# A change to a kernel

A Trainium2 kernel in raw Bass. Each change is traced through the code before it is run; then its result is given, and at the end why.

## The inputs

The reference program's inputs, by name, type and shape:

~~~text
L0_attn_query: float32 [2, 512, 256]
L0_attn_w_q: float32 [256, 2048]
L0_attn_b_q: float32 [2048]
L0_attn_w_k: float32 [256, 2048]
L0_attn_b_k: float32 [2048]
L0_attn_w_v: float32 [256, 2048]
L0_attn_b_v: float32 [2048]
L0_attn_w_o: float32 [2048, 256]
L0_attn_b_o: float32 [256]
L0_ffn_wg_router: float32 [32, 256]
L0_ffn_w_gate: float32 [32, 256, 176]
L0_ffn_w_up: float32 [32, 256, 176]
L0_ffn_w_down: float32 [32, 176, 256]
L0_ffn_ws_gate: float32 [256, 352]
L0_ffn_ws_up: float32 [256, 352]
L0_ffn_ws_down: float32 [352, 256]
L0_c: float32 [2, 256]
L0_wmod: float32 [256, 1536]
L1_attn_Wq: float32 [192, 256]
L1_attn_Wk: float32 [192, 256]
L1_attn_Wv: float32 [384, 256]
L1_attn_Wa: float32 [6, 256]
L1_attn_Wb: float32 [6, 256]
L1_attn_A_log: float32 [6]
L1_attn_dt_bias: float32 [6]
L1_attn_conv_q_w: float32 [192, 1, 4]
L1_attn_conv_k_w: float32 [192, 1, 4]
L1_attn_conv_v_w: float32 [384, 1, 4]
L1_attn_Wg: float32 [384, 256]
L1_attn_norm_w: float32 [64]
L1_attn_Wo: float32 [256, 384]
L1_ffn_gate_w: float32 [32, 256]
L1_ffn_w_gate_up: float32 [32, 256, 352]
L1_ffn_w_down: float32 [32, 176, 256]
L1_ffn_ws_gate_up: float32 [256, 704]
L1_ffn_ws_down: float32 [352, 256]
L1_c: float32 [2, 256]
L1_wmod: float32 [256, 1536]
~~~

## The kernel

This version passes the check below. Parts that the changes do not touch are left out, as marked.

~~~python
from contextlib import ExitStack, contextmanager
import numpy as np
import concourse.bass as bass
import concourse.mybir as mybir
F32 = mybir.dt.float32
BF16 = mybir.dt.bfloat16
F16 = mybir.dt.float16
I32 = mybir.dt.int32
ALU = mybir.AluOpType
ACT = mybir.ActivationFunctionType
X = mybir.AxisListType.X
P = 128
B, T, D = 2, 512, 256
TOK = B * T
NT = TOK // P
TB = T // P
KT = D // P
NMOD = 6 * D
HEADS, HD = 16, 128
SCALE = float(HD) ** -0.5
E, TOPK, F = 32, 6, 176
FH = F // 2
# ... lines 23 to 30 left out
SB = SLOTS // P
DH, DK, DV = 6, 32, 64
QKV = DH * (2 * DK + DV)
CH = 96
NCH = QKV // CH
TAPS = 4
LEVELS = [2, 4, 8, 16, 32, 64]
NEG = -1.0e30
CF = {}
# ... lines 40 to 44 left out
CF_W = _at
# ... lines 46 to 50 left out
CB_W = _at
def constants():
    i = np.arange(P)
    cf = np.zeros((P, CF_W), np.float32)
# ... lines 55 to 66 left out
    cb = np.zeros((P, CB_W), np.float32)
# ... lines 68 to 76 left out
def stage(nc, *names, gathers=0):
    NAMES["stage"] = NAMES.get("stage", 0) + 1
    guards = [nc.semaphore(f"{n}_s{NAMES['stage']}") for n in names]
    sems = [g.__enter__() for g in guards]
    SEMS.append((gathers, guards, sems))
    yield sems
def renew(nc):
    with nc.Block() as block:
        @block.sync
        def _(sp):
            for n, _, sems in SEMS:
                for s in sems[n:]:
                    sp.sem_clear(s)
    for n, guards, _ in reversed(SEMS):
# ... lines 91 to 93 left out
class Steps:
    def __init__(self, engine, sem, base=0):
        self.engine, self.sem, self.base, self.n = engine, sem, base, 0
    def __call__(self, ins):
        ins.then_inc(self.sem, 1)
        self.n += 1
        self.engine.wait_ge(self.sem, self.base + self.n)
NAMES = {}
# ... lines 102 to 170 stand in the diff
        self.nc, self.k, self.layer, self.shift, self.banks = nc, k, layer, shift, banks
        self.moments, self.root, self.shaped, self.scaled, self.hT_full, self.hT_used = sems
        self.st = ctx.enter_context(sbuf(nc, "st", [P, NT, 6], F32))
        self.mv = ctx.enter_context(sbuf(nc, "mv", [P, NT, 2], F32))
        self.rt = ctx.enter_context(sbuf(nc, "rt", [P, NT], F32))
    def vector_moments(self, step, half):
# ... lines 177 to 185 left out
    def scalar_root(self, act, half):
        s = slice(half * TB, (half + 1) * TB)
        act.wait_ge(self.moments, half + 1)
        self.nc.scalar.activation(self.rt[:, s], self.rt[:, s], ACT.Sqrt).then_inc(self.root, 1)
    def vector_scale(self, dve, step, half):
# ... lines 191 to 195 left out
        for t in tiles:
            last = v.tensor_scalar(k.h[:, t], k.x[:, t], self.mv[:, t, 0:1], self.rt[:, t:t + 1],
                                   ALU.subtract, ALU.mult)
            if t % 2:
                step(last)
                for u in (t - 1, t):
                    v.tensor_tensor(k.h[:, u], k.h[:, u], k.mod[:, self.layer, half, (self.shift + 1) * D:
                                                                (self.shift + 2) * D], ALU.mult).then_inc(self.shaped, 1)
    def gpsimd_shift(self, pool, half):
        k = self.k
        for t in range(half * TB, (half + 1) * TB):
            pool.wait_ge(self.shaped, t + 1)
            self.nc.gpsimd.tensor_tensor(k.h[:, t], k.h[:, t], k.mod[:, self.layer, half, self.shift * D:
                                                                     (self.shift + 1) * D], ALU.add
                                         ).then_inc(self.scaled, 1)
    def tensor_transpose(self, pe, half):
        if half:
            pe.wait_ge(self.hT_used, KT)
        for kt in range(KT):
# ... lines 215 to 217 left out
                    pe.wait_ge(self.scaled, t + 1)
                last = self.nc.tensor.transpose(self.k.ps[:, self.banks[kt], q * P:(q + 1) * P],
                                                self.k.h[:, t, kt * P:(kt + 1) * P], self.k.identf)
            last.then_inc(self.hT_full, 1)
    def scalar_evacuate(self, act, half):
        for kt in range(KT):
# ... lines 224 to 254 stand in the diff
    with stage(nc, *names) as sems, ExitStack() as ctx:
        (w0_in, w1_in, bias_in, pj0_full, pj1_full, pj0_used, pj1_used, s_full, max_done, p_done, sums_inv,
         p_scaled, t0_full, t1_full, t0_used, t1_used, o_full, o_used) = sems
        w_in = [w0_in, w1_in]
        pj_full, pj_used = [pj0_full, pj1_full], [pj0_used, pj1_used]
        def sb(name, shape, dt=F32):
            return ctx.enter_context(sbuf(nc, name, shape, dt))
# ... lines 262 to 275 left out
        with nc.Block() as block:
            @block.sync
            def _(sp):
                sp.dma_start(bias[:], k.ins["b_qkv"]).then_inc(bias_in, 16)
                for h in range(2):
                    sp.dma_start(w[:, h], k.ins["w_qkv"][h]).then_inc(w_in[h], 16)
                def load(h, slot):
                    sp.wait_ge(pj_full[1], 3 * (h - 1))
                    sp.dma_start(w[:, slot], k.ins["w_qkv"][bass.ds(h, 1)].rearrange("o p a b c -> (o p) a b c")
                                 ).then_inc(w_in[slot], 16)
# ... lines 286 to 289 left out
            def _(pe):
                pe.wait_ge(bias_in, 16)
                fill = [0, 0]
                def project(h, slot, parts, banks=(0, 1)):
                    if "q" in parts:
                        pe.wait_ge(w_in[slot], 8 * (h - slot) + 16)
# ... lines 296 to 384 left out
            def _(dve):
# ... lines 386 to 391 left out
                def maxima(h, b):
                    u = 2 * h + b
                    for n, tiles in enumerate(s_banks):
                        dve.wait_ge(s_full, 3 * u + n + 1)
                        for q, col in tiles:
                            last = nc.vector.tensor_reduce(nmax[:, b, q:q + 1], k.ps[:, S0 + n, col:col + (q + 1) * P],
                                                           axis=X, op=ALU.max, negate=True)
# ... lines 399 to 429 left out
            def _(pool):
                def scale(h, b):
# ... lines 432 to 440 left out
            def _(act):
# ... lines 442 to 494 left out
class AttentionOut:
    NAMES = ["b_in", "y_full", "y_used"]
    def __init__(self, nc, k, ctx, sems, attn, wo):
        self.nc, self.k, self.attn, self.wo = nc, k, attn, wo
        self.b_in, self.y_full, self.y_used = sems
        self.bo = ctx.enter_context(sbuf(nc, "bo", [P, D], F32))
        self.y = ctx.enter_context(sbuf(nc, "y", [P, 2, D], F32))
# ... lines 502 to 513 left out
    def vector_tile(self, dve, step, t, bank):
        v, k, y = self.nc.vector, self.k, self.y[:, t % 2]
        if t == 0:
            dve.wait_ge(self.b_in, 16)
        dve.wait_ge(self.y_full, t + 1)
        step(v.tensor_tensor(y, k.ps[:, bank, 0:D], self.bo[:], ALU.add))
        dve.sem_inc(self.y_used, 1)
        step(v.tensor_tensor(y, y, k.mod[:, 0, t // TB, 2 * D:3 * D], ALU.mult))
        step(v.tensor_tensor(k.x[:, t], k.x[:, t], y, ALU.add))
# ... lines 523 to 530 left out
class DeltaOut:
    NAMES = ["w_in", "n_in", "sq_done", "sum_done", "root_done", "w_done", "og_done", "t_full", "t_used", "y_full",
             "y_used"]
    NJ = DH * DV // P
    def __init__(self, nc, k, ctx, sems, gate, o_all):
        self.nc, self.k, self.gate, self.o_all = nc, k, gate, o_all
# ... lines 537 to 556 left out
    def vector_before(self, dve, step, half):
# ... lines 558 to 563 left out
        step(v.tensor_reduce(ms, self.sq[:, half * TB:(half + 1) * TB].rearrange("p t (h d) -> p t h d", d=DV),
                             axis=X, op=ALU.add))
# ... lines 566 to 582 left out
    def transpose(self, pe, t):
        pe.wait_ge(self.og_done, t + 1)
        if t >= 2:
            pe.wait_ge(self.t_used, t - 1)
        for j in range(self.NJ):
            last = self.nc.tensor.transpose(self.k.ps[:, 2 + t % 2, j * P:(j + 1) * P],
                                            self.o_all[:, t, j * P:(j + 1) * P], self.k.identf)
        last.then_inc(self.t_full, 1)
# ... lines 591 to 603 left out
    def vector_tile(self, dve, step, t, bank):
        v, k, y = self.nc.vector, self.k, self.y[:, t % 2]
        dve.wait_ge(self.y_full, t + 1)
        step(v.tensor_tensor(y, k.ps[:, bank, 0:D], k.mod[:, 1, t // TB, 2 * D:3 * D], ALU.mult))
        dve.sem_inc(self.y_used, 1)
        step(v.tensor_tensor(k.x[:, t], k.x[:, t], y, ALU.add))
def route_stage(nc, k, n, h_dram, Residual, *residual_buffers):
# ... lines 611 to 616 left out
    with stage(nc, *names) as sems, stage(nc, *Norm.NAMES) as norm_sems, \
# ... lines 618 to 628 left out
        rep = sb("rep", [P, NT, E + 2])
# ... lines 630 to 646 left out
        gate = sb("sgate", [P, 2, T])
# ... lines 648 to 650 left out
        before, ones = k.cb[:, slice(*CB["before"])], k.cb[:, slice(*CB["ones"])]
        LOGITS, TABLE, GUB, YB = 0, 1, 2, 6
        units = [(half, c, at, w) for half in range(2) for c, (at, w) in enumerate(FS_CHUNKS)]
        norm = Norm(nc, k, ctx, norm_sems, n, 3, (LOGITS, TABLE))
        residual = Residual(nc, k, ctx, residual_sems, *residual_buffers)
        with nc.Block() as block:
            @block.sync
            def _(sp):
                residual.sync_loads(sp)
                sp.dma_start(wr[:], k.ins[f"router{n}"]).then_inc(w_in, 16)
                sp.dma_start(wgu[:], k.ins[f"ws_gu{n}"]).then_inc(ws_in, 16)
                for c, (at, w) in enumerate(FS_CHUNKS):
                    sp.dma_start(wd[0:w, c], k.ins[f"ws_down{n}"][at:at + w, :]).then_inc(ws_in, 16)
                sp.wait_ge(norm.scaled, NT)
                sp.dma_start(h_dram.rearrange("(t p) d -> p t d", p=P), k.h[:]).then_inc(h_out, 16)
                sp.wait_ge(h_out, 16)
            @block.tensor
            def _(pe):
# ... lines 669 to 724 left out
            def _(act):
# ... lines 726 to 751 left out
                for t in range(NT):
# ... lines 753 to 755 left out
                    nc.scalar.activation(rhs[:, t % HOTS], hot_a[:, t % HOTS], ACT.Copy,
                                         scale=k.cf[:, CF["token"][0] + t:CF["token"][0] + t + 1]).then_inc(rhs_done, 1)
            @block.gpsimd
            def _(pool):
                residual.gpsimd_before(pool)
                norm.gpsimd_shift(pool, 0)
                norm.gpsimd_shift(pool, 1)
                for m, (half, c, at, w) in enumerate(units):
                    pool.wait_ge(gate_done, m + 1)
                    nc.gpsimd.tensor_tensor(ac[0:w, c, half * T:(half + 1) * T], gate[0:w, m % 2], up[0:w, m % 2],
                                            ALU.mult).then_inc(act_done, 1)
            @block.vector
            def _(dve):
# ... lines 769 to 781 left out
                if n == 1:
                    step(v.tensor_reduce(gx[:, :, 0:GROUPS], lg[:].rearrange("p t (g e) -> p t g e", g=GROUPS),
                                         axis=X, op=ALU.max))
# ... lines 785 to 854 left out
def expert_stage(nc, k, n, h_dram, y_dram):
# ... lines 856 to 859 left out
    XS = min(2, GU)
    WS = 4
    nb = -(-cap // P)
    rows = min(cap, P)
# ... lines 864 to 867 left out
    with stage(nc, *names, gathers=2) as sems, ExitStack() as ctx:
        (x0_in, x1_in, w0_in, w1_in, w2_in, w3_in, ids_done, xT0_full, xT1_full, xT0_used, xT1_used, gu_full,
         gate_done, act_done, y_full, y_done, y0_out, y1_out, zero_done, zero_out, ids_seen) = sems
        w_in, x_in, y_out = [w0_in, w1_in, w2_in, w3_in], [x0_in, x1_in], [y0_out, y1_out]
# ... lines 872 to 876 left out
        ids = sb("ids", [P, XS, SB], I32)
        xe = sb("xe", [P, XS, SB, D])
        xT = sb("xT", [P, XS, KT, SLOTS])
        gate = sb("gate", [FH, 2, cap])
# ... lines 881 to 884 left out
        with nc.Block() as block:
            @block.sync
            def _(sp):
# ... lines 888 to 899 left out
            def _(pool):
                nc.gpsimd.memset(zero[:], 0.0).then_inc(zero_done, 1)
                def gather(g, slot):
                    nc.gpsimd.tensor_copy(ids[:, slot], k.table[:, bass.ds(g * SB, SB)]).then_inc(ids_done, 1)
                    pool.wait_ge(ids_done, g + 1)
                    pool.sem_inc(ids_seen, 1)
                    for s in range(SB):
                        nc.gpsimd.indirect_dma_start(
                            out=xe[:, slot, s], out_offset=None, in_=h_dram,
                            in_offset=bass.IndirectOffsetOnAxis(ap=ids[:, slot, s:s + 1], axis=0),
                        ).then_inc(x_in[slot], 16)
# ... lines 911 to 917 left out
            def _(pe):
                def transpose(turn, j):
                    g, slot = turn * GU + j, j % XS
                    pe.wait_ge(x_in[slot], turn * (16 * SB * GU // XS) + 16 * SB * (j // XS + 1))
                    for kt in range(KT):
                        pe.wait_ge(xT_used[kt], g + 1)
                        for s in range(SB):
                            last = nc.tensor.transpose(k.ps[:, XT + kt, s * P:(s + 1) * P],
                                                       xe[:, slot, s, kt * P:(kt + 1) * P], k.identf)
                        last.then_inc(xT_full[kt], 1)
                def gate_up(turn, i):
                    g, slot, col = turn * GU + i // per, (i // per) % XS, (i % per) * cap
                    pe.wait_ge(w_in[i % WS], turn * (32 * U // WS) + 32 * (i // WS + 1))
# ... lines 931 to 970 left out
            def _(act):
                def output(turn, i):
# ... lines 973 to 977 left out
                    nc.scalar.copy(yf, pf[:, 0:nb * D]).then_inc(y_done, 1)
                    act.wait_ge(y_done, e + 2)
                    act.dma_start(y_dram[bass.ds(e * cap, cap), :].rearrange("(s p) d -> p s d", p=rows),
                                  ye[0:rows, slot]).then_inc(y_out[slot], 16)
                act.wait_ge(zero_done, 1)
                act.dma_start(y_dram[E * cap:E * cap + 1, :], zero[:]).then_inc(zero_out, 16)
                act.sem_inc(xT_used[1], 1)
                act.sem_inc(y_done, 1)
                for s in y_out:
                    act.sem_inc(s, 16)
                def slots_on_chip(turn, j):
                    act.wait_ge(xT_full[1], turn * GU + j + 1)
                    nc.scalar.copy(xT[:, j % XS, 1], k.ps[:, XT + 1, 0:SLOTS]).then_inc(xT_used[1], 1)
                def gate_of(turn, i):
                    act.wait_ge(gu_full, turn * U + i + 1)
                    nc.scalar.activation(gate[:], k.ps[0:FH, GUB:GUB + 2, 0:cap], ACT.Silu).then_inc(gate_done, 1)
                def step(turn, i, last):
                    if per == 1 and not (last and i + 2 >= U):
                        slots_on_chip(turn, i + 2)
                    if per > 1 and i == U - 1 and not last:
                        slots_on_chip(turn, GU)
                    if not (last and i == U - 1):
                        gate_of(turn, i + 1)
                    output(turn, i)
# ... lines 1002 to 1013 left out
            def _(dve):
                dve.sem_inc(xT_used[0], 1)
                dve.sem_inc(act_done, 1)
# ... lines 1017 to 1023 left out
                def step(turn, i, last):
                    if per == 1 and not (last and i + 2 >= U):
                        slots_on_chip(turn, i + 2)
                    if per > 1 and i == U - 1 and not last:
                        slots_on_chip(turn, GU)
                    if not (last and i == U - 1):
                        act_of(turn, i + 1)
                for j in range(XS):
                    slots_on_chip(0, j)
                act_of(0, 0)
                with dve.Fori(0, turns - 1) as turn:
                    for i in range(U):
# ... lines 1036 to 1098 stand in the diff
            return ctx.enter_context(sbuf(nc, name, shape, dt))
        NGAB = DH * DV + 2 * DH
        wq = sb("wq", [P, KT, QKV])
        wg = sb("wg", [P, KT, NGAB])
        cw = sb("cw", [CH, NCH, TAPS])
        al = sb("al", [P, 2, DH])
        cv = sb("cv", [CH, 2, T])
        ab = sb("ab", [P, NT, 2 * DH])
        xa = sb("xa", [P, NT, DH])
        u = sb("u", [P, NT, DH])
        s = sb("s", [P, NT, DH])
        s2 = sb("s2", [P, NT, DH])
        pl = sb("pl", [P, NT, DH])
        sq = sb("sq", [P, NT, 2 * DH * DK])
# ... lines 1113 to 1118 stand in the diff
                sp.dma_start(wg[:], k.ins["w_gab"]).then_inc(w_in, 16)
                sp.dma_start(wq[:], k.ins["w_qkv1"]).then_inc(w_in, 16)
                sp.dma_start(cw[:], k.ins["conv"]).then_inc(v_in, 16)
                sp.dma_start(al[:, 0], k.ins["A_log"].partition_broadcast(P)).then_inc(v_in, 16)
# ... lines 1123 to 1136 stand in the diff
                        last = nc.tensor.matmul(k.ps[0:CH, XB + m % 2, :], wq[:, kt, c * CH:(c + 1) * CH],
                                                k.hT[:, kt, b * T:(b + 1) * T], start=kt == 0, stop=kt == KT - 1)
                    last.then_inc(x_full[m % 2], 1)
                def transpose(m):
                    pe.wait_ge(conv_done, m + 1)
                    if m >= 2:
                        pe.wait_ge(t_used, m - 1)
                    for q in range(TB):
# ... lines 1145 to 1163 stand in the diff
                nc.tensor.matmul(k.ps[:, CUM, 0:n], k.cf[:, slice(*CF["upto"])], gf, start=True, stop=True)
# ... lines 1165 to 1184 stand in the diff
                act.wait_ge(sq_done, 1)
                nc.scalar.activation(ss[:], ss[:], ACT.Sqrt).then_inc(root_done, 1)
                act.wait_ge(cum_full, 1)
                n = NT * DH
                nc.scalar.activation(cum[:].rearrange("p a t h -> p (a t h)"), k.ps[:, CUM, 0:2 * n], ACT.Exp)
                nc.scalar.activation(tot[:].rearrange("p t h -> p (t h)"), k.ps[0:DK, CUM, 2 * n:3 * n],
                                     ACT.Exp).then_inc(cum_done, 1)
            @block.vector
# ... lines 1193 to 1210 stand in the diff
                        if back < TAPS - 1:
                            step(ins)
# ... lines 1213 to 1218 stand in the diff
                step(v.tensor_tensor(s[:], s[:], u[:], ALU.mult))
                step(v.tensor_tensor(s2[:], s[:], s[:], ALU.mult))
                step(v.tensor_scalar(pl[:], s2[:], 1.0 / 17, None, ALU.mult))
                for d in (15, 13, 11, 9, 7, 5, 3):
                    step(v.scalar_tensor_tensor(pl[:], pl[:], 1.0 / d, s2[:], ALU.add, ALU.mult))
                step(v.scalar_tensor_tensor(pl[:], pl[:], 1.0, s[:], ALU.add, ALU.mult))
                step(v.tensor_scalar(xa[:], xa[:], 0.0, None, ALU.max))
                step(v.scalar_tensor_tensor(xa[:], pl[:], 2.0, xa[:], ALU.mult, ALU.add))
                v.scalar_tensor_tensor(g[:], xa[:], -1.0, al[:, 0].unsqueeze(1).broadcast_to([P, NT, DH]),
                                       ALU.mult, ALU.mult).then_inc(g_done, 1)
                dve.wait_ge(t_used, B * NCH)
# ... lines 1230 to 1244 left out
def delta_stage(nc, k, qkv, g, scl, tot, o_all):
# ... lines 1246 to 1254 left out
    with stage(nc, *names) as sems, ExitStack() as ctx:
        per = len(names) // B
        (l_full, l_used, r_full, r_used, prep_done, decay_done, y_done, lev_done, pool_step, s_step, s_zero) = (
            [sems[b * per + i] for b in range(B)] for i in range(per))
# ... lines 1259 to 1288 left out
        with nc.Block() as block:
            @block.gpsimd
            def _(pool):
# ... lines 1292 to 1294 left out
                def prepare(c, b):
# ... lines 1296 to 1308 left out
                    scaled(wr[b][:, :, DV:], k_at, DK, SKBG).then_inc(prep_done[b], 1)
# ... lines 1310 to 1334 left out
            def _(pe):
# ... lines 1336 to 1437 left out
            def _(act):
# ... lines 1439 to 1441 left out
                def right(c, b, i, out, src):
                    act.wait_ge(r_full[b], c * NRF + i + 1)
                    nc.scalar.activation(out, src, ACT.Copy).then_inc(r_used[b], 1)
                for b in range(B):
                    act.sem_inc(l_used[b], 1)
                    act.sem_inc(r_used[b], 1)
# ... lines 1448 to 1467 left out
            def _(dve):
                v = nc.vector
                with dve.Fori(0, TB) as c:
                    for b in range(B):
                        dve.wait_ge(l_used[b], c * NLF + 1)
                        gt = g[:, bass.ds(c + b * TB, 1)].rearrange("p o h -> p (o h)").unsqueeze(2)
                        v.tensor_tensor(gs[b], k.cf[:, slice(*CF["after"])].unsqueeze(1).broadcast_to([P, DH, P]),
                                        gt.broadcast_to([P, DH, P]), ALU.mult).then_inc(decay_done[b], 1)
# ... lines 1476 to 1494 left out
                    for b in range(B):
# ... lines 1496 to 1500 left out
                        v.tensor_tensor(state[b][:], state[b][:],
                                        k.ps[0:DK, bank(b, 1), 0:DH * DV].rearrange("p (h d) -> p h d", d=DV),
                                        ALU.add).then_inc(r_used[b], 1)
class Kernel:
    pass
def build(nc, ins, out):
# ... lines 1507 to 1509 left out
    k.ins = ins
    ctx = ExitStack()
    with ctx:
        def sb(name, shape, dt=F32):
            return ctx.enter_context(sbuf(nc, name, shape, dt))
        k.ps = ctx.enter_context(nc.psum_tensor("ps", [P, 8, 512], F32))
        k.x = sb("x", [P, NT, D])
        k.h = sb("h", [P, NT, D])
        k.hT = sb("hT", [P, KT, TOK])
        k.mod = sb("mod", [P, 2, B, NMOD])
        k.cf = sb("cf", [P, CF_W])
        k.cb = sb("cb", [P, CB_W], BF16)
        k.identf = k.cf[:, slice(*CF["ident"])]
        k.identb = k.cb[:, slice(*CB["ident"])]
        k.future = k.cb[:, slice(*CB["future"])]
        k.sh = sb("sh", [P, NT, D])
        k.slot = sb("slot", [P, NT, TOPK], I32)
        k.wk = sb("wk", [P, NT, TOPK])
        k.table = sb("table", [P, E * CAP[0] // P], I32)
# ... lines 1529 to 1536 stand in the diff
            with nc.Block() as block:
                @block.sync
                def _(sp):
                    sp.dma_start(wo[:], ins["w_o"]).then_inc(k.wo_in, 16)
# ... lines 1541 to 1549 stand in the diff
            gate = buf("gate_act", [P, NT, DH * DV])
            g = buf("g", [P, NT, DH])
            tot = buf("tot", [DK, NT, DH])
# ... lines 1553 to 1563 stand in the diff
    def rows(m, p=P):
        return np.ascontiguousarray(m.reshape(m.shape[0] // p, p, *m.shape[1:]).swapaxes(0, 1))
    o = {}
    o["cf"], o["cb"] = constants()
    o["x"] = rows(g["L0_attn_query"].reshape(TOK, D))
    for n in (0, 1):
        o[f"c{n}"] = rows(g[f"L{n}_c"].T)
        o[f"wmod{n}"] = rows(g[f"L{n}_wmod"])
    qkv = np.stack([g[f"L0_attn_w_{c}"].reshape(KT, P, HEADS, HD) for c in "qkv"])
# ... lines 1573 to 1594 left out
def kernel(**inputs):
# ... lines 1596 to 1599 left out
    ins = {n[3:]: nc.dram_tensor(n, v.shape, mybir.dt.from_np(v.dtype), kind="ExternalInput").ap()
# ... lines 1601 to 1606 left out
~~~

## The check

Each version is built for the chip and then run in the instruction-level simulator with its race detector on. The run must end, and the outputs must be finite and agree with the reference within bounds. A version can fail by a data race, a semaphore race, a deadlock, NaN or inf, wrong values, a read of memory that it has not written, or a refusal by the build. The simulator fills memory that was never written with NaN and refuses most reads of bytes that still belong to an earlier tile.

## Change 1, to the kernel above

~~~diff
--- before.py
+++ after.py
@@ -102,69 +102,50 @@
 def sbuf(nc, name, shape, dt=F32):
     NAMES[name] = NAMES.get(name, -1) + 1
     return nc.sbuf_tensor(f"{name}_{NAMES[name]}" if NAMES[name] else name, shape, dt)
-def load_stage(nc, k):
-    with stage(nc, "const_in", "c_in", "silu_done", "rep_done", "rows_full", "rows_used", "dve_step") as (
-            const_in, c_in, silu_done, rep_done, rows_full, rows_used, dve_step), ExitStack() as ctx:
-        ct = ctx.enter_context(sbuf(nc, "ct", [P, 2, KT, B], F32))
-        cs = ctx.enter_context(sbuf(nc, "cs", [P, 2, KT, B], F32))
-        rep = ctx.enter_context(sbuf(nc, "rep", [P, 2 * KT * B, P], F32))
-        wm = ctx.enter_context(sbuf(nc, "wm", [P, 2, KT, NMOD], F32))
-        sign = ctx.enter_context(sbuf(nc, "sign", [P, 2, B, D], F32))
-        with nc.Block() as block:
-            @block.sync
-            def _(sp):
-                for l in range(2):
-                    sp.dma_start(ct[:, l], k.ins[f"c{l}"]).then_inc(c_in, 16)
-                sp.dma_start(k.cf[:], k.ins["cf"]).then_inc(const_in, 16)
-                sp.dma_start(k.cb[:], k.ins["cb"]).then_inc(const_in, 16)
-                sp.dma_start(k.x[:], k.ins["x"]).then_inc(const_in, 16)
-                sp.wait_ge(const_in, 48)
-            @block.scalar
-            def _(act):
-                for l in range(2):
-                    act.dma_start(wm[:, l], k.ins[f"wmod{l}"]).then_inc(c_in, 16)
-                act.wait_ge(c_in, 64)
-                nc.scalar.activation(cs[:], ct[:], ACT.Silu).then_inc(silu_done, 1)
-            @block.tensor
-            def _(pe):
-                pe.wait_ge(rep_done, 1)
-                pe.wait_ge(c_in, 64)
-                n = 0
-                for l in range(2):
-                    for b in range(B):
-                        for c in range(3):
-                            if n >= 8:
-                                pe.wait_ge(rows_used, n - 7)
-                            for kt in range(KT):
-                                last = nc.tensor.matmul(k.ps[:, n % 8, :], rep[:, (l * KT + kt) * B + b, :],
-                                                        wm[:, l, kt, 512 * c:512 * c + 512],
-                                                        start=kt == 0, stop=kt == KT - 1)
-                            last.then_inc(rows_full, 1)
-                            n += 1
-            @block.vector
-            def _(dve):
-                step = Steps(dve, dve_step)
-                dve.wait_ge(silu_done, 1)
-                nc.vector.tensor_copy(rep[:], cs[:].rearrange("p l k b -> p (l k b)").unsqueeze(2)
-                                      .broadcast_to([P, 2 * KT * B, P])).then_inc(rep_done, 1)
-                n = 0
-                for l in range(2):
-                    for b in range(B):
-                        for c in range(3):
-                            dve.wait_ge(rows_full, n + 1)
-                            nc.vector.tensor_copy(k.mod[:, l, b, 512 * c:512 * c + 512],
-                                                  k.ps[:, n % 8, :]).then_inc(rows_used, 1)
-                            n += 1
-                dve.wait_ge(rows_used, n)
-                m = k.mod[:].rearrange("p l b (s d) -> p (l b) s d", d=D)
-                for s in (1, 4):
-                    step(nc.vector.tensor_scalar_add(m[:, :, s, :], m[:, :, s, :], 1.0))
-                sg = sign[:].rearrange("p l b d -> p (l b) d")
-                for s in (2, 5):
-                    step(nc.vector.tensor_scalar(sg, m[:, :, s, :], 0.0, 2.0, ALU.is_ge, ALU.mult))
-                    step(nc.vector.tensor_scalar_add(sg, sg, -1.0))
-                    step(nc.vector.tensor_tensor(m[:, :, s, :], m[:, :, s, :], sg, ALU.mult))
-                    step(nc.vector.scalar_tensor_tensor(m[:, :, s, :], m[:, :, s, :], 0.25, sg, ALU.max, ALU.mult))
+class Modulation:
+    NAMES = ["c_in", "silu_done", "rep_done", "rows_full", "rows_used"]
+    FILLS = [(b, c) for b in range(B) for c in range(NMOD // 512)]
+    def __init__(self, nc, k, ctx, sems, layer):
+        self.nc, self.k, self.layer = nc, k, layer
+        self.c_in, self.silu_done, self.rep_done, self.rows_full, self.rows_used = sems
+        self.ct = ctx.enter_context(sbuf(nc, "ct", [P, KT, B], F32))
+        self.rep = ctx.enter_context(sbuf(nc, "rep", [P, KT * B, P], F32))
+        self.wm = ctx.enter_context(sbuf(nc, "wm", [P, KT, NMOD], F32))
+        self.sign = ctx.enter_context(sbuf(nc, "sign", [P, B, 2, D], F32))
+    def scalar_loads(self, act):
+        act.dma_start(self.ct[:], self.k.ins[f"c{self.layer}"]).then_inc(self.c_in, 16)
+        act.dma_start(self.wm[:], self.k.ins[f"wmod{self.layer}"]).then_inc(self.c_in, 16)
+    def scalar_silu(self, act):
+        act.wait_ge(self.c_in, 32)
+        self.nc.scalar.activation(self.ct[:], self.ct[:], ACT.Silu).then_inc(self.silu_done, 1)
+    def vector_repeat(self, dve):
+        dve.wait_ge(self.silu_done, 1)
+        self.nc.vector.tensor_copy(self.rep[:], self.ct[:].rearrange("p k b -> p (k b)").unsqueeze(2)
+                                   .broadcast_to([P, KT * B, P])).then_inc(self.rep_done, 1)
+    def tensor_rows(self, pe):
+        pe.wait_ge(self.c_in, 32)
+        pe.wait_ge(self.rep_done, 1)
+        for n, (b, c) in enumerate(self.FILLS):
+            for kt in range(KT):
+                last = self.nc.tensor.matmul(self.k.ps[:, n, :], self.rep[:, kt * B + b, :],
+                                             self.wm[:, kt, 512 * c:512 * c + 512], start=kt == 0, stop=kt == KT - 1)
+            last.then_inc(self.rows_full, 1)
+    def scalar_rows(self, act):
+        for n, (b, c) in enumerate(self.FILLS):
+            act.wait_ge(self.rows_full, n + 1)
+            self.nc.scalar.copy(self.k.mod[:, self.layer, b, 512 * c:512 * c + 512],
+                                self.k.ps[:, n, :]).then_inc(self.rows_used, 1)
+    def vector_scales(self, dve, step):
+        dve.wait_ge(self.rows_used, len(self.FILLS))
+        m = self.k.mod[:, self.layer].rearrange("p b (s d) -> p b s d", d=D)[:, :, 1:5:3]
+        step(self.nc.vector.tensor_scalar_add(m, m, 1.0))
+    def vector_gates(self, step):
+        v, sg = self.nc.vector, self.sign[:]
+        m = self.k.mod[:, self.layer].rearrange("p b (s d) -> p b s d", d=D)[:, :, 2:6:3]
+        step(v.tensor_scalar(sg, m, 0.0, 2.0, ALU.is_ge, ALU.mult))
+        step(v.tensor_scalar_add(sg, sg, -1.0))
+        step(v.tensor_tensor(m, m, sg, ALU.mult))
+        step(v.scalar_tensor_tensor(m, m, 0.25, sg, ALU.max, ALU.mult))
 class Norm:
     NAMES = ["moments", "root", "shaped", "scaled", "hT_full", "hT_used"]
     def __init__(self, nc, k, ctx, sems, layer, shift, banks):
@@ -224,31 +205,47 @@
             act.wait_ge(self.hT_full, half * KT + kt + 1)
             self.nc.scalar.copy(self.k.hT[:, kt, half * T:(half + 1) * T],
                                 self.k.ps[:, self.banks[kt], :]).then_inc(self.hT_used, 1)
-def norm_stage(nc, k, layer, shift):
-    with stage(nc, "dve_step", *Norm.NAMES) as (dve_step, *sems), ExitStack() as ctx:
-        norm = Norm(nc, k, ctx, sems, layer, shift, (0, 1))
+def first_stage(nc, k):
+    with stage(nc, "x_in", "const_in", "dve_step") as (x_in, const_in, dve_step), \
+            stage(nc, *Modulation.NAMES) as mod_sems, stage(nc, *Norm.NAMES) as norm_sems, ExitStack() as ctx:
+        mod = Modulation(nc, k, ctx, mod_sems, 0)
+        norm = Norm(nc, k, ctx, norm_sems, 0, 0, (6, 7))
         with nc.Block() as block:
+            @block.sync
+            def _(sp):
+                sp.dma_start(k.x[:], k.ins["x"]).then_inc(x_in, 16)
+                sp.dma_start(k.cf[:], k.ins["cf"]).then_inc(const_in, 16)
+                sp.dma_start(k.cb[:], k.ins["cb"]).then_inc(const_in, 16)
+            @block.scalar
+            def _(act):
+                mod.scalar_loads(act)
+                mod.scalar_silu(act)
+                for half in range(2):
+                    norm.scalar_root(act, half)
+                mod.scalar_rows(act)
+                for half in range(2):
+                    norm.scalar_evacuate(act, half)
+            @block.tensor
+            def _(pe):
+                mod.tensor_rows(pe)
+                pe.wait_ge(const_in, 32)
+                for half in range(2):
+                    norm.tensor_transpose(pe, half)
             @block.vector
             def _(dve):
                 step = Steps(dve, dve_step)
-                for half in range(2):
-                    norm.vector_moments(step, half)
+                dve.wait_ge(x_in, 16)
+                norm.vector_moments(step, 0)
+                mod.vector_repeat(dve)
+                norm.vector_moments(step, 1)
+                mod.vector_scales(dve, step)
                 for half in range(2):
                     norm.vector_scale(dve, step, half)
+                mod.vector_gates(step)
             @block.gpsimd
             def _(pool):
                 for half in range(2):
                     norm.gpsimd_shift(pool, half)
-            @block.scalar
-            def _(act):
-                for half in range(2):
-                    norm.scalar_root(act, half)
-                for half in range(2):
-                    norm.scalar_evacuate(act, half)
-            @block.tensor
-            def _(pe):
-                for half in range(2):
-                    norm.tensor_transpose(pe, half)
 def attention_stage(nc, k, attn):
     names = ["w0_in", "w1_in", "bias_in", "pj0_full", "pj1_full", "pj0_used", "pj1_used", "s_full", "max_done",
              "p_done", "sums_inv", "p_scaled", "t0_full", "t1_full", "t0_used", "t1_used", "o_full", "o_used"]
@@ -1036,63 +1033,59 @@
                         step(turn, i, False)
                 for i in range(U):
                     step(turns - 1, i, True)
-def combine_stage(nc, k, n, y_dram, out=None):
-    with stage(nc, "g0_in", "g1_in", "ids_done", "ids_seen", "tile_done", "dve_step", "out_done", gathers=2) as (
-            g0_in, g1_in, ids_done, ids_seen, tile_done, dve_step, out_done), ExitStack() as ctx:
-        g_in = [g0_in, g1_in]
-        ids = ctx.enter_context(sbuf(nc, "cids", [P, 2, TOPK], I32))
-        rows = ctx.enter_context(sbuf(nc, "rows", [P, 2, TOPK, D], F32))
-        acc = ctx.enter_context(sbuf(nc, "acc", [P, 2, D], F32))
-        STEPS = TOPK + 1
+class Combine:
+    NAMES = ["g0_in", "g1_in", "g2_in", "g3_in", "tile_done"]
+    BUFS = 4
+    def __init__(self, nc, k, ctx, sems, n, y_dram):
+        self.nc, self.k, self.n, self.y_dram = nc, k, n, y_dram
+        self.g_in, self.tile_done = sems[:self.BUFS], sems[self.BUFS]
+        self.rows = ctx.enter_context(sbuf(nc, "rows", [P, self.BUFS, TOPK, D], F32))
+        self.acc = ctx.enter_context(sbuf(nc, "acc", [P, 2, D], F32))
+    def gpsimd_tile(self, pool, t):
+        if t >= self.BUFS:
+            pool.wait_ge(self.tile_done, t - self.BUFS + 1)
+        for c in range(TOPK):
+            self.nc.gpsimd.indirect_dma_start(
+                out=self.rows[:, t % self.BUFS, c], out_offset=None, in_=self.y_dram,
+                in_offset=bass.IndirectOffsetOnAxis(ap=self.k.slot[:, t, c:c + 1], axis=0),
+            ).then_inc(self.g_in[t % self.BUFS], 16)
+    def vector_tile(self, dve, step, t):
+        v, k, acc = self.nc.vector, self.k, self.acc[:, t % 2]
+        dve.wait_ge(self.g_in[t % self.BUFS], 16 * TOPK * (t // self.BUFS + 1))
+        for c in range(TOPK):
+            step(v.scalar_tensor_tensor(acc, self.rows[:, t % self.BUFS, c], k.wk[:, t, c:c + 1],
+                                        k.sh[:, t] if c == 0 else acc, ALU.mult, ALU.add))
+        step(v.tensor_tensor(acc, acc, k.mod[:, self.n, t // TB, 5 * D:6 * D], ALU.mult))
+        step(v.tensor_tensor(k.x[:, t], k.x[:, t], acc, ALU.add))
+        dve.sem_inc(self.tile_done, 1)
+def last_stage(nc, k, y_dram, out):
+    with stage(nc, *Combine.NAMES, gathers=Combine.BUFS) as sems, stage(nc, "dve_step", "out_done") as (
+            dve_step, out_done), ExitStack() as ctx:
+        combine = Combine(nc, k, ctx, sems, 1, y_dram)
         with nc.Block() as block:
             @block.gpsimd
             def _(pool):
-                def gather(t, slot):
-                    nc.gpsimd.tensor_copy(ids[:, slot], k.slot[:, bass.ds(t, 1)].rearrange("p o c -> p (o c)")
-                                          ).then_inc(ids_done, 1)
-                    pool.wait_ge(ids_done, t + 1)
-                    pool.sem_inc(ids_seen, 1)
-                    for c in range(TOPK):
-                        nc.gpsimd.indirect_dma_start(
-                            out=rows[:, slot, c], out_offset=None, in_=y_dram,
-                            in_offset=bass.IndirectOffsetOnAxis(ap=ids[:, slot, c:c + 1], axis=0),
-                        ).then_inc(g_in[slot], 16)
-                for t in range(2):
-                    gather(t, t)
-                with pool.Fori(1, NT // 2) as turn:
-                    for s in range(2):
-                        pool.wait_ge(tile_done, 2 * turn + s - 1)
-                        gather(2 * turn + s, s)
+                for t in range(NT):
+                    combine.gpsimd_tile(pool, t)
             @block.vector
             def _(dve):
-                v = nc.vector
-                for b in range(B):
-                    with dve.Fori(0, TB // 2) as turn:
-                        for s in range(2):
-                            t = turn * 2 + (b * TB + s)
-                            dve.wait_ge(g_in[s], turn * (16 * TOPK) + 16 * TOPK * (b * TB // 2 + 1))
-                            step = Steps(dve, dve_step, t * STEPS)
-                            x = k.x[:, bass.ds(t, 1)].rearrange("p o d -> p (o d)")
-                            sh = k.sh[:, bass.ds(t, 1)].rearrange("p o d -> p (o d)")
-                            for c in range(TOPK):
-                                step(v.scalar_tensor_tensor(
-                                    acc[:, s], rows[:, s, c], k.wk[:, bass.ds(t, 1), c].rearrange("p o -> p o"),
-                                    sh if c == 0 else acc[:, s], ALU.mult, ALU.add))
-                            step(v.tensor_tensor(acc[:, s], acc[:, s], k.mod[:, n, b, 5 * D:6 * D], ALU.mult))
-                            v.tensor_tensor(x, x, acc[:, s], ALU.add).then_inc(tile_done, 1)
+                step = Steps(dve, dve_step)
+                for t in range(NT):
+                    combine.vector_tile(dve, step, t)
             @block.sync
             def _(sp):
-                if out is not None:
-                    sp.wait_ge(tile_done, NT)
-                    sp.dma_start(out, k.x[:]).then_inc(out_done, 16)
-                    sp.wait_ge(out_done, 16)
+                for t in range(NT):
+                    sp.wait_ge(combine.tile_done, t + 1)
+                    sp.dma_start(out[:, t], k.x[:, t]).then_inc(out_done, 16)
+                sp.wait_ge(out_done, 16 * NT)
 SK, SKB, SQ, SQG, SKBG, SKE, SVB = range(7)
-def delta_project_stage(nc, k, qkv, gate, g, scl, tot):
-    names = ["w_in", "v_in", "ab_full", "x0_full", "x1_full", "x0_used", "x1_used", "conv_done", "t_full", "t_used",
+def delta_project_stage(nc, k, y_dram, qkv, gate, g, scl, tot):
+    names = ["w_in", "v_in", "ab_full", "x0_full", "x1_full", "x0_used", "x1_used", "tap_done", "conv_done", "t_full", "t_used",
              "gate_full", "gate_used", "abs_done", "exp_done", "sig_done", "sq_done", "root_done", "g_done",
              "cum_full", "cum_done", "dve_step"]
-    with stage(nc, *names) as sems, ExitStack() as ctx:
-        (w_in, v_in, ab_full, x0_full, x1_full, x0_used, x1_used, conv_done, t_full, t_used, gate_full, gate_used,
+    with stage(nc, *names) as sems, stage(nc, *Combine.NAMES, gathers=Combine.BUFS) as combine_sems, \
+            stage(nc, *Modulation.NAMES) as mod_sems, stage(nc, *Norm.NAMES) as norm_sems, ExitStack() as ctx:
+        (w_in, v_in, ab_full, x0_full, x1_full, x0_used, x1_used, tap_done, conv_done, t_full, t_used, gate_full, gate_used,
          abs_done, exp_done, sig_done, sq_done, root_done, g_done, cum_full, cum_done, dve_step) = sems
         x_full, x_used = [x0_full, x1_full], [x0_used, x1_used]
         def sb(name, shape, dt=F32):
@@ -1113,6 +1106,9 @@
         ss = sb("ss", [P, NT, 2 * DH])
         cum = sb("cum", [P, 2, NT, DH])
         XB, TBK, GB, AB, CUM = 0, 2, 4, 6, 7
+        combine = Combine(nc, k, ctx, combine_sems, 0, y_dram)
+        mod = Modulation(nc, k, ctx, mod_sems, 1)
+        norm = Norm(nc, k, ctx, norm_sems, 1, 0, (AB, CUM))
         with nc.Block() as block:
             @block.sync
             def _(sp):
@@ -1123,14 +1119,8 @@
                 sp.dma_start(al[:, 1], k.ins["dt_bias"].partition_broadcast(P)).then_inc(v_in, 16)
             @block.tensor
             def _(pe):
-                pe.wait_ge(w_in, 32)
-                for t in range(NT):
-                    for kt in range(KT):
-                        last = nc.tensor.matmul(k.ps[:, AB, t * 2 * DH:(t + 1) * 2 * DH], k.hT[:, kt, t * P:(t + 1) * P],
-                                                wg[:, kt, DH * DV:], start=kt == 0, stop=kt == KT - 1)
-                last.then_inc(ab_full, 1)
                 def project(m):
-                    c, b = divmod(m, B)
+                    b, c = divmod(m, NCH)
                     if m >= 2:
                         pe.wait_ge(x_used[m % 2], m // 2)
                     for kt in range(KT):
@@ -1145,19 +1135,34 @@
                         last = nc.tensor.transpose(k.ps[:, TBK + m % 2, q * CH:(q + 1) * CH], cv[:, m % 2, q * P:(q + 1) * P],
                                                    k.identf[0:CH, 0:CH])
                     last.then_inc(t_full, 1)
-                project(0)
-                for m in range(1, B * NCH):
-                    project(m)
-                    if m % 2:
-                        t = m // 2
-                        if t >= 2:
-                            pe.wait_ge(gate_used, t - 1)
-                        for kt in range(KT):
-                            last = nc.tensor.matmul(k.ps[:, GB + t % 2, 0:DH * DV], k.hT[:, kt, t * P:(t + 1) * P],
-                                                    wg[:, kt, 0:DH * DV], start=kt == 0, stop=kt == KT - 1)
-                        last.then_inc(gate_full, 1)
-                    transpose(m - 1)
-                transpose(B * NCH - 1)
+                def gates(t):
+                    if t >= 2:
+                        pe.wait_ge(gate_used, t - 1)
+                    for kt in range(KT):
+                        last = nc.tensor.matmul(k.ps[:, GB + t % 2, 0:DH * DV], k.hT[:, kt, t * P:(t + 1) * P],
+                                                wg[:, kt, 0:DH * DV], start=kt == 0, stop=kt == KT - 1)
+                    last.then_inc(gate_full, 1)
+                mod.tensor_rows(pe)
+                pe.wait_ge(w_in, 32)
+                for half in range(2):
+                    norm.tensor_transpose(pe, half)
+                    pe.wait_ge(norm.hT_used, KT * (half + 1))
+                    if half == 0:
+                        pe.wait_ge(mod.rows_used, len(mod.FILLS))
+                    if half == 1:
+                        for t in range(NT):
+                            for kt in range(KT):
+                                last = nc.tensor.matmul(k.ps[:, AB, t * 2 * DH:(t + 1) * 2 * DH],
+                                                        k.hT[:, kt, t * P:(t + 1) * P], wg[:, kt, DH * DV:],
+                                                        start=kt == 0, stop=kt == KT - 1)
+                        last.then_inc(ab_full, 1)
+                    for m in range(half * NCH, (half + 1) * NCH):
+                        project(m)
+                        if m % 2:
+                            gates(m // 2)
+                        if m > half * NCH:
+                            transpose(m - 1)
+                    transpose((half + 1) * NCH - 1)
                 pe.wait_ge(g_done, 1)
                 gf = g[:].rearrange("p t h -> p (t h)")
                 n = NT * DH
@@ -1165,20 +1170,46 @@
                 nc.tensor.matmul(k.ps[:, CUM, n:2 * n], k.cf[:, slice(*CF["after"])], gf, start=True, stop=True)
                 nc.tensor.matmul(k.ps[0:DK, CUM, 2 * n:3 * n], k.cf[:, slice(*CF["ones"])], gf,
                                  start=True, stop=True).then_inc(cum_full, 1)
+            @block.gpsimd
+            def _(pool):
+                for t in range(NT):
+                    combine.gpsimd_tile(pool, t)
+                    if t == TB + 1:
+                        norm.gpsimd_shift(pool, 0)
+                norm.gpsimd_shift(pool, 1)
             @block.scalar
             def _(act):
-                for m in range(B * NCH):
-                    c, b = divmod(m, B)
+                def first_tap(m):
+                    b, c = divmod(m, NCH)
+                    act.wait_ge(x_full[m % 2], m // 2 + 1)
+                    if m >= 2:
+                        act.wait_ge(t_full, m - 1)
+                    nc.scalar.activation(cv[:, m % 2], k.ps[0:CH, XB + m % 2, :], ACT.Copy,
+                                         scale=cw[:, c, TAPS - 1:TAPS]).then_inc(tap_done, 1)
+                def convolved(m):
+                    b, c = divmod(m, NCH)
                     act.wait_ge(t_full, m + 1)
                     nc.scalar.activation(qkv[:, b * TB:(b + 1) * TB, c * CH:(c + 1) * CH],
                                          k.ps[:, TBK + m % 2, 0:TB * CH].rearrange("p (t c) -> p t c", c=CH),
                                          ACT.Silu).then_inc(t_used, 1)
-                    if m % 2:
-                        t = m // 2
-                        act.wait_ge(gate_full, t + 1)
-                        nc.scalar.activation(gate[:, t], k.ps[:, GB + t % 2, 0:DH * DV], ACT.Silu).then_inc(gate_used, 1)
+                mod.scalar_loads(act)
+                mod.scalar_silu(act)
+                mod.scalar_rows(act)
+                act.wait_ge(v_in, 48)
+                for half in range(2):
+                    norm.scalar_root(act, half)
+                    norm.scalar_evacuate(act, half)
+                    for m in range(half * NCH, (half + 1) * NCH):
+                        first_tap(m)
+                        if m % 2:
+                            t = m // 2
+                            act.wait_ge(gate_full, t + 1)
+                            nc.scalar.activation(gate[:, t], k.ps[:, GB + t % 2, 0:DH * DV], ACT.Silu
+                                                 ).then_inc(gate_used, 1)
+                        if m > half * NCH:
+                            convolved(m - 1)
+                    convolved((half + 1) * NCH - 1)
                 act.wait_ge(abs_done, 1)
-                act.wait_ge(v_in, 48)
                 nc.scalar.activation(al[:, 0], al[:, 0], ACT.Exp)
                 nc.scalar.activation(u[:], u[:], ACT.Exp).then_inc(exp_done, 1)
                 nc.scalar.activation(scl[:, :, SVB], ab[:, :, DH:2 * DH], ACT.Sigmoid).then_inc(sig_done, 1)
@@ -1193,18 +1224,10 @@
             def _(dve):
                 step = Steps(dve, dve_step)
                 v = nc.vector
-                dve.wait_ge(v_in, 48)
-                dve.wait_ge(ab_full, 1)
-                step(v.tensor_copy(ab[:], k.ps[:, AB, 0:NT * 2 * DH].rearrange("p (t c) -> p t c", c=2 * DH)))
-                step(v.tensor_tensor(xa[:], ab[:, :, 0:DH], al[:, 1].unsqueeze(1).broadcast_to([P, NT, DH]), ALU.add))
-                v.scalar_tensor_tensor(u[:], xa[:], -1.0, xa[:], ALU.mult, ALU.min).then_inc(abs_done, 1)
-                for m in range(B * NCH):
-                    c, b = divmod(m, B)
-                    dve.wait_ge(x_full[m % 2], m // 2 + 1)
-                    if m >= 2:
-                        dve.wait_ge(t_full, m - 1)
+                def convolve(m):
+                    b, c = divmod(m, NCH)
                     y, x = cv[:, m % 2], k.ps[0:CH, XB + m % 2, :]
-                    step(v.tensor_scalar(y, x, cw[:, c, TAPS - 1:TAPS], None, ALU.mult))
+                    dve.wait_ge(tap_done, m + 1)
                     for back in range(1, TAPS):
                         ins = v.scalar_tensor_tensor(y[:, back:], x[:, 0:T - back], cw[:, c, TAPS - 1 - back:TAPS - back],
                                                      y[:, back:], ALU.mult, ALU.add)
@@ -1213,6 +1236,29 @@
                     ins.then_inc(conv_done, 1)
                     dve.wait_ge(conv_done, m + 1)
                     dve.sem_inc(x_used[m % 2], 1)
+                mod.vector_repeat(dve)
+                for t in range(TB):
+                    combine.vector_tile(dve, step, t)
+                norm.vector_moments(step, 0)
+                mod.vector_scales(dve, step)
+                norm.vector_scale(dve, step, 0)
+                dve.wait_ge(v_in, 48)
+                for t in range(TB, NT):
+                    combine.vector_tile(dve, step, t)
+                    for m in range(2 * (t - TB), 2 * (t - TB) + 2):
+                        if t < NT - 1:
+                            convolve(m)
+                norm.vector_moments(step, 1)
+                norm.vector_scale(dve, step, 1)
+                for m in range(NCH - 2, NCH):
+                    convolve(m)
+                dve.wait_ge(ab_full, 1)
+                step(v.tensor_copy(ab[:], k.ps[:, AB, 0:NT * 2 * DH].rearrange("p (t c) -> p t c", c=2 * DH)))
+                step(v.tensor_tensor(xa[:], ab[:, :, 0:DH], al[:, 1].unsqueeze(1).broadcast_to([P, NT, DH]), ALU.add))
+                v.scalar_tensor_tensor(u[:], xa[:], -1.0, xa[:], ALU.mult, ALU.min).then_inc(abs_done, 1)
+                for m in range(NCH, B * NCH):
+                    convolve(m)
+                mod.vector_gates(step)
                 dve.wait_ge(exp_done, 1)
                 step(v.tensor_scalar_add(s[:], u[:], 2.0))
                 step(v.reciprocal(s[:], s[:]))
@@ -1529,8 +1575,7 @@
         h_dram = nc.dram_tensor("h_rows", [TOK, D], F32).ap()
         y_dram = [nc.dram_tensor(f"y_rows{n}", [E * CAP[n] + 1, D], F32).ap() for n in (0, 1)]
         k.wo_in = ctx.enter_context(nc.semaphore("wo_in"))
-        load_stage(nc, k)
-        norm_stage(nc, k, 0, 0)
+        first_stage(nc, k)
         with ExitStack() as scope:
             attn = scope.enter_context(sbuf(nc, "attn", [P, HEADS * B, T], F32))
             wo = scope.enter_context(sbuf(nc, "wo", [P, HEADS, D], F32))
@@ -1541,9 +1586,7 @@
             attention_stage(nc, k, attn)
             route_stage(nc, k, 0, h_dram, AttentionOut, attn, wo)
         expert_stage(nc, k, 0, h_dram, y_dram[0])
-        combine_stage(nc, k, 0, y_dram[0])
         renew(nc)
-        norm_stage(nc, k, 1, 0)
         with ExitStack() as scope:
             def buf(name, shape):
                 return scope.enter_context(sbuf(nc, name, shape))
@@ -1553,11 +1596,11 @@
             o_all = buf("o_all", [P, NT, DH * DV])
             scl = buf("scl", [P, NT, 7, DH])
             with sbuf(nc, "qkv", [P, NT, QKV]) as qkv:
-                delta_project_stage(nc, k, qkv, gate, g, scl, tot)
+                delta_project_stage(nc, k, y_dram[0], qkv, gate, g, scl, tot)
                 delta_stage(nc, k, qkv, g, scl, tot, o_all)
             route_stage(nc, k, 1, h_dram, DeltaOut, gate, o_all)
         expert_stage(nc, k, 1, h_dram, y_dram[1])
-        combine_stage(nc, k, 1, y_dram[1], out)
+        last_stage(nc, k, y_dram[1], out)
         return k
 def layouts(a):
     g = {name: np.asarray(v) for name, v in a.items()}
~~~

### Trace

1. Hunks in order.
- `load_stage` becomes class `Modulation`: buffers `ct`, `rep`, `wm`, `sign`, 5 semaphores, `FILLS` of 2*3 = 6 in banks 0..5.
- `norm_stage` becomes `first_stage`: Modulation of layer 0 plus Norm on banks (6, 7), with `x_in` and `const_in`.
- `combine_stage` becomes `Combine`: 4 row slots, `g_in` x4, `tile_done`, `k.slot` read directly. `last_stage` writes `out` tile by tile.
- `delta_project_stage` takes in Combine, Modulation 1 and Norm(1, 0, (AB, CUM)). It changes the unit order to `divmod(m, NCH)`, adds `tap_done`, and moves the first tap to ScalarE.
- `build` calls the new stages, and the layer 0 combine now comes after `renew`.

2. First stage, order. ACT: loads, silu, root 0, root 1, rows, evacuate. DVE: moments 0, repeat, moments 1, scales, scale 0, scale 1, gates. Does ACT root 1 hold up something DVE needs earlier? Root 1 needs `moments` = 2. DVE reaches that after `vector_repeat`, which needs only `silu_done`, issued before the roots. PE rows need `rep_done`, then ACT copies them out. No cycle.

3. First stage, data. `x_in` 16 is one DMA. `const_in` 32 is the full sum of two DMAs, as the Trainium skill requires ("DMA: Bandwidth & Descriptors": only the full count says the data has landed). `c_in` 32 likewise covers both loads. Rows use banks 0..5 and transposes use 6 and 7, so no bank is shared. `1:5:3` picks parts 1 and 4, `2:6:3` picks 2 and 5. GpSimd reads part 0 while gates rewrite 2 and 5: disjoint. `sign` is [P, B, 2, D], matching m. Whether `vector_moments` needs a constant from `k.cf` lies in left-out lines.

4. Combine slots. Pool tile 4 waits `tile_done` >= 1 and tile 7 waits >= 4, each releasing slot t % 4. DVE waits 96*(t//4+1): tile 0 for 96, tile 4 for 192. The 6 gathers of tile 4 are issued only after `tile_done` 1, which follows the wait for 96, so the counts do not mix. `tile_done` is a `sem_inc` after `step` has waited on the last write. Pool order: tiles 0..5, shift 0, tiles 6, 7, shift 1. Tile 5 needs `tile_done` 2, which DVE gives before moments 0.

5. Space in the delta stage. Added: rows 24576, acc 2048, wm 12288, rep 2048, sign 4096, small rest, about 45 KB. The printed remainder is about 57 KB of persistent x, h, hT, mod and sh, 50 KB of gate, o_all, qkv and scl, and 26 KB of wq, wg, cv and sq. With the unseen constants this is about 185 KB, below the usable 208 KiB by more than 5 KiB.

6. PSUM in the delta stage. PE waits `mod.rows_used` 6 before projecting into banks 0 and 1, so rows are gone. `ab` matmuls into bank 6 follow `hT_used` >= 4, after both evacuations of that bank. CUM in bank 7 follows `g_done`. Closed.

7. NCH = 6*(64+64)/96 = 768/96 = 8. DVE in half 0: scale 0, tile 4, convolve 0, 1, tile 5, convolve 2, 3, tile 6, convolve 4, 5, tile 7, then `norm.vector_moments(step, 1)`, `norm.vector_scale(dve, step, 1)`, then `for m in range(NCH - 2, NCH): convolve(m)`, i.e. 6 and 7.

8. ACT in half 0: root 0, evacuate 0, then m = 0..7 of `first_tap(m)`, gate on odd m, `convolved(m - 1)`, and last `convolved(7)`. Only after this does half = 1 issue `norm.scalar_root(act, 1)`. First trips: first_tap(0) needs x_full[0] 1; first_tap(1), gate 0; convolved(0) needs `t_full` 1, so PE transpose(0), so `conv_done` 1, so DVE convolve(0) with `tap_done` 1. These turn.

9. Middle trip, m = 6: first_tap(6) waits `t_full` >= 5, satisfied through convolve(4). convolved(5) waits `t_full` >= 6, which needs `conv_done` 6 from convolve(5), issued by DVE after tile 6. That passes. DVE then does tile 7 (Pool gathered it after shift 0 and `tile_done` 4) and moments 1.

10. m = 7: first_tap(7) waits `t_full` >= 6 and passes; gate 3 passes. convolved(6) executes `act.wait_ge(t_full, 7)`. PE transpose(6) waits `pe.wait_ge(conv_done, 7)`. `conv_done` 7 comes only from DVE convolve(6), which stands behind `vector_scale(dve, step, 1)`.

11. Does `vector_scale` of half 1 wait for ACT? Its first lines are left out. What is printed: `scalar_root` is the only writer of `rt` by Sqrt and increments `root`; `vector_scale` reads `self.rt[:, t:t + 1]` and is given `dve`, which its printed lines never use and `vector_moments` does not take. `root` has no printed waiter elsewhere. The consuming wait therefore belongs there, for `root` >= 2 in half 1. ACT issues that increment after convolved(7). The cycle is: DVE scale 1 -> ACT root 1 -> ACT convolved(6) -> PE transpose(6) -> DVE convolve(6) -> DVE scale 1.

12. Can an engine slip past? Each engine meets its waits in program order, and no other instruction raises `conv_done`, `t_full` or `root`. PE is also stopped at transpose(6), ahead of half 1. The cycle holds on every schedule.

13. Remaining places. x bank reuse: first_tap writes `cv[:, m % 2]` after `t_full` m - 1, so the prior transpose has read it. ACT and DVE accesses of bank XB are ordered by `tap_done` and `x_used`. `last_stage`: sync waits `tile_done` t + 1 before each store and 16*NT at the end, a full count.

14. Weighing: nothing in the first stage or the combine fails on the printed lines. The forecast is a deadlock in `delta_project_stage`, certain once DVE reaches half 1's scale, with ACT held at `t_full` 7, PE at `conv_done` 7 and DVE at `root` 2. The only reservation is that the wait on `root` is in left-out lines.

Verdict before the run: it deadlocks (chance of passing: 4 in 100).

### Result

The version deadlocked.

~~~text
DeadlockException: Deadlock detected!
simulate(): machine quiescent with 27 timeline(s) still parked — deadlock:
  core 0 I-2854: parked on SemWait { wait: SyncWait { sync_type: semaphore, id: 189, ant_name: Some("conv_done_s9"), wait_mode: sem_ge_imm, wait_value: Some(7), wait_reg: None }, receive_overhead_ns: 12 }
  core 0 I-3142: parked on SemWait { wait: SyncWait { sync_type: semaphore, id: 215, ant_name: Some("shaped_s12"), wait_mode: sem_ge_imm, wait_value: Some(5), wait_reg: None }, receive_overhead_ns: 35 }
  core 0 I-3217: parked on SemWait { wait: SyncWait { sync_type: semaphore, id: 190, ant_name: Some("t_full_s9"), wait_mode: sem_ge_imm, wait_value: Some(7), wait_reg: None }, receive_overhead_ns: 8 }
  core 0 I-3519: parked on SemWait { wait: SyncWait { sync_type: semaphore, id: 214, ant_name: Some("root_s12"), wait_mode: sem_ge_imm, wait_value: Some(2), wait_reg: None }, receive_overhead_ns: 7 }
[cut]
~~~

## Trying a fix

Steps 10 and 11 found this fault. The cut message shows four of 27 timelines: `conv_done_s9` at 7 (PE), `t_full_s9` at 7 (ACT), `root_s12` at 2 (DVE), and `shaped_s12` at 5 (Pool, a bystander). The repair runs `convolve(6)` and `convolve(7)` before half 1's `vector_scale`.

~~~diff
--- before.py
+++ after.py
@@ -1250,7 +1250,7 @@
                             convolve(m)
                 norm.vector_moments(step, 1)
-                norm.vector_scale(dve, step, 1)
                 for m in range(NCH - 2, NCH):
                     convolve(m)
+                norm.vector_scale(dve, step, 1)
                 dve.wait_ge(ab_full, 1)
                 step(v.tensor_copy(ab[:], k.ps[:, AB, 0:NT * 2 * DH].rearrange("p (t c) -> p t c", c=2 * DH)))
~~~

`convolve(6)` and `convolve(7)` need only `tap_done` 7 and 8, which ACT gives after `t_full` 5 and 6. They let PE reach `t_full` 8 and ACT reach root 1, which releases the scale, Pool's shift and PE's half 1. Counts, buffers and space stay the same. The remaining risk is a race or a wrong value in half 1 or the later stages, which the deadlock kept from running. Chance of passing: 86 in 100.

The patched version passed the check.

The pass confirms that the swap frees the cycle and that nothing behind it fails the check; the patched version was not run on a chip. This cures the fault. It gives up running half 1's scale ahead of `convolve(6)` and `convolve(7)`, while the moments stay ahead of both. ACT's half-0 loop is another place to mend, with root 1 directly ahead of `convolved(6)`, untested here.

## Why change 1 failed

The rule comes from the code: each engine meets its waits in program order, so an increment queued behind a wait that depends on it never happens.

Before the change, `norm_stage` was a stage of its own, run before `delta_project_stage`. ACT issued both roots there before either evacuation, and no convolution wait stood between them.

A chip would hang too: the Trainium skill's "Debugging Trainium Hangs" names unsatisfiable semaphore waits as a cause of kernel hangs (not run on a chip).

The trace in hindsight. The forecast was right, and steps 10 and 11 decided it. Step 11 rested on left-out lines of `vector_scale` and inferred the wait from its `dve` argument, which the printed lines do not use; the parked wait on `root_s12` for value 2 bears it out. Step 5's total leaned on unseen constants and an estimate; the version reached the simulator, so it was not refused for space. Step 3 left open whether `vector_moments` needs a constant from `k.cf`; the patched version leaves `first_stage` unchanged and passed, so the check found no missing wait there.

To carry over. When one engine's work is placed ahead of other work in its queue, check that the engine feeding it issues its increment before any wait of its own that depends, directly or through a third engine, on the work now behind. Follow the last trips of a loop as well as the first: here the early ones turn freely and the last ones do not.
